# A change to a kernel

A Trainium2 kernel in raw Bass. Each change is traced through the code before it is run; then its result is given, and at the end why.

## The inputs

From the reference program:

~~~python
kernel_name = 'mk_vit_tower_d1_tok_img1024_r4_467c8d'
~~~

The reference program's inputs, by name, type and shape:

~~~text
x: float32 [64, 3, 224, 224]
L0_tok_W: float32 [256, 768]
L0_tok_b: float32 [256]
L0_attn_Wq: float32 [256, 256]
L0_attn_Wk: float32 [256, 256]
L0_attn_Wv: float32 [256, 256]
L0_attn_Wu: float32 [256, 256]
L0_attn_Wo: float32 [256, 256]
L0_ffn_input_patterns: float32 [2048, 256]
L0_ffn_process_input_weights: float32 [1024, 2048]
L0_ffn_process_values: float32 [1024, 128]
L0_ffn_output_input_weights: float32 [2048, 128]
L0_ffn_output_patterns: float32 [2048, 256]
~~~

## The kernel

This version passes the check below. Parts that the changes do not touch are left out, as marked.

~~~python
from contextlib import ExitStack
import numpy as np
import concourse.bass as bass
from concourse import mybir
F32 = mybir.dt.float32
F32R = mybir.dt.float32r
I32 = mybir.dt.int32
I16 = mybir.dt.int16
BF16 = mybir.dt.bfloat16
ALU = mybir.AluOpType
ACT = mybir.ActivationFunctionType
AX = mybir.AxisListType
P = 128
# ... lines 14 to 18 left out
KEY_ROUNDS = 8
PAIR = 2
# ... lines 21 to 31 left out
        self.cols = self.width // self.patch
# ... lines 33 to 40 left out
        self.n_proc, self.d_pv = process_v.shape
# ... lines 42 to 46 left out
class Weights:
    def __init__(self, nc, kept, ctx, s):
        def sb(name, shape, dt):
            return ctx.enter_context(nc.sbuf_tensor(name, shape, dt))
        self.ident = kept.enter_context(nc.sbuf_tensor("ident", [P, P], F32))
        self.acts = kept.enter_context(nc.sbuf_tensor("acts", [P, s.images * s.in_tiles], F32))
        self.head_mask = sb("head_mask", [P, P], F32)
        self.bias = sb("bias", [P, s.halves], F32)
# ... lines 55 to 58 left out
class Pixels:
    SLOTS = 6
    QUARTER = 32
# ... lines 62 to 71 left out
    def load(self, eng, p, j, c, n):
        s, slot, rows = self.s, self.slot(j, c), self.QUARTER // PAIR
        first = ((p * PAIR + n) * s.chans + c) * s.rows - self.BEFORE
        for g in range(4):
            at = g * self.QUARTER + n * rows
# ... lines 77 to 83 left out
def tower(nc, s, w, loaded_pixels, tok_w, tok_b, pos, mats, patterns, h2_dram):
    with ExitStack() as ctx:
        def sb(name, shape, dt=F32):
            return ctx.enter_context(nc.sbuf_tensor(name, shape, dt))
        def sem(name):
            return ctx.enter_context(nc.semaphore(name))
        T, D, T2 = s.tile, s.dim, s.ptok
        HALF_W = s.cols // 2
        CHANS, QUARTER = s.chans, Pixels.QUARTER
        FFN_BANKS = 4
        FFN = s.in_tiles
# ... lines 95 to 128 left out
        fb = [ctx.enter_context(nc.psum_tensor(f"ffn{b}", [P, 512], F32)) for b in range(FFN_BANKS)]
        h2_stored = [sem(f"h2_stored{n}") for n in range(2)]
        tok_in, pat_in, bias_in, bias_made = sem("tok_in"), sem("pat_in"), sem("bias_in"), sem("bias_made")
        mats_in = [sem(f"{n}_in") for n in "qkvuo"]
        consts, kv_cleared = sem("consts_made"), sem("kv_cleared")
        summed, averaged, centred = sem("rows_summed"), sem("rows_averaged"), sem("weights_centred")
        wt_turned, wt_high, wt_low = sem("wt_turned"), sem("wt_high"), sem("wt_low")
# ... lines 136 to 140 left out
        for m in range(5):
            for d in range(s.halves):
                dst = w.wo if m == 4 else w.qkvu
                at = 0 if m == 4 else m * D
# ... lines 145 to 153 left out
        tok_done, h_turned = sem("tok_done"), sem("h_turned")
        q_done, kvu_done, kv_done = sem("q_done"), sem("kvu_done"), sem("kv_done")
        heads_done, g_turned, wo_done = sem("heads_done"), sem("g_turned"), sem("wo_done")
        x2_turned, ffn_done = sem("x2_turned"), sem("ffn_done")
        patch_high, h_t_made, h_copied, q_made = sem("patch_high"), sem("h_t_made"), sem("h_copied"), sem("q_made")
        k_made, tanh_made, squares_made = sem("k_made"), sem("tanh_made"), sem("squares_made")
        g_high, x2_high, gelu_done = sem("g_high"), sem("x2_high"), sem("gelu_done")
        pixels_turned, newton_step, scale_made = sem("pixels_turned"), sem("newton_step"), sem("scale_made")
        patch_low, h_low, stats_made, moments_made = sem("patch_low"), sem("h_low"), sem("stats_made"), sem("moments_made")
        v_made, gate_made, kv_masked, head_sq_made = sem("v_made"), sem("gate_made"), sem("kv_masked"), sem("head_sq_made")
        heads_gated, g_made, g_low, h2_made = sem("heads_gated"), sem("g_made"), sem("g_low"), sem("h2_made")
        x2_made, x2_low, sums_kept = sem("x2_made"), sem("x2_low"), sem("sums_kept")
        pool_step, rstd_made, rstd2_made = sem("pool_step"), sem("rstd_made"), sem("rstd2_made")
# ... lines 167 to 171 left out
        def tok_cols(img, t):
            at = img * s.tokens + t * T
# ... lines 174 to 176 left out
        HALF_P = P // 2
# ... lines 178 to 180 left out
        waited = {e.engine: sem(f"waited_{n}") for n, e in (("pe", nc.tensor), ("dve", nc.vector), ("pool", nc.gpsimd))}
# ... lines 182 to 188 left out
        def run_pair(steps, i, j, before=True, after=True, later=True):
# ... lines 190 to 232 left out
        def _(sp):
            def load(p, j):
                for c in range(CHANS):
                    sp.wait_ge(pixels_turned, CHANS * (p - 2) + c + 1)
                    for n in range(PAIR):
                        loaded_pixels.load(sp, p, j, c, n)
            def store(i, j):
                p = 2 * i + j
                sp.wait_ge(h2_made, 2 * p + 2)
                for n in range(PAIR):
                    at = p * PAIR + n
# ... lines 244 to 247 left out
            for e in range(s.halves):
                for h in range(2):
                    rows = tok_w[e * P:(e + 1) * P].rearrange("e (g h x) -> h e g x", h=2, g=4)
                    sp.dma_start(tok_nat[:, e, h].rearrange("p (g x) -> p g x", g=4), rows[h]).then_inc(tok_in, 16)
            for c in range(CHANS):
                loaded_pixels.load(sp, 0, 0, c, 0)
            sp.dma_start(pat_nat[:], patterns.rearrange("(t p) d -> p t d", p=P)).then_inc(pat_in, 16)
# ... lines 255 to 266 left out
            for j in range(2):
                sp.wait_ge(h2_stored[j], 16 * 2 * PAIR * s.quads)
        @block.tensor
        def _(pe):
            def turn_weights(n):
                kind, src, _ = groups[n]
# ... lines 273 to 336 left out
            def kvu_proj(i, j, n):
# ... lines 338 to 346 left out
                at = (1 + mat) * D
# ... lines 348 to 355 left out
            def kv_prod(i, j, _):
# ... lines 357 to 359 left out
                for img in range(PAIR):
                    for m in range(s.halves):
                        at = (img * s.halves + m) * HALF_P
                        for t in range(2):
                            for u in range(2):
                                cols = slice(m * P + u * HALF_P, m * P + (u + 1) * HALF_P)
# ... lines 366 to 393 left out
            def wo(i, j, _):
                p = 2 * i + j
                pe.wait_ge(g_low, 2 * p + 2)
                for img in range(PAIR):
                    for t in range(2):
                        n = 0
                        for d in range(s.halves):
                            for a, b in passes(*g_ts, *w.wo):
                                last = pe.matmul(gb[TURN_H[img]][0:T, t * D:(t + 1) * D], a[:, d, tok_cols(img, t)],
# ... lines 403 to 425 left out
        def _(act):
            def weights_high(n):
                _, src, (hi, _) = groups[n]
                act.wait_ge(wt_turned, n + 1)
                act.activation(hi, fb[n % FFN_BANKS][:, 0:P * len(src)], ACT.Copy).then_inc(wt_high, 1)
            def start():
# ... lines 432 to 435 left out
                with nc.allow_non_contiguous_dma("256 words of bias and position"):
# ... lines 437 to 448 left out
            def split_pixels(p, j, ks):
# ... lines 450 to 452 left out
                act.activation(patch_part(patch[0], ks), turned_pixels(ks), ACT.Copy).then_inc(patch_high, 1)
            def tok(i, j):
                p = 2 * i + j
                since(act, kvu_done, 6 * p)
                for m in range(s.halves):
                    act.wait_ge(tok_done, 2 * p + m + 1)
                    act.activation(h_ts[0][:, m], gb[TOK[m]][:, 0:T2], ACT.Identity, bias=w.bias[:, m:m + 1])
                    act.activation(h_t[:, m], gb[TOK[m]][:, 0:T2], ACT.Identity,
                                   bias=w.bias[:, m:m + 1]).then_inc(h_t_made, 1)
            def copy_h(i, j):
                p = 2 * i + j
                since(act, h2_made, 2 * p)
                for img in range(PAIR):
                    act.wait_ge(h_turned, 2 * p + img + 1)
                    act.activation(flat(h[:, img]), gb[2 + img][0:T, :], ACT.Copy).then_inc(h_copied, 1)
            def q_relu(i, j, _):
                p = 2 * i + j
                since(act, heads_done, 2 * p)
                for m in range(s.halves):
                    act.wait_ge(q_done, 2 * p + m + 1)
                    act.activation(q_t[:, m], gb[m][:, 0:T2], ACT.Relu, scale=s.head ** -0.5).then_inc(q_made, 1)
            def k_relu_or_tanh(i, j, n):
                p = 2 * i + j
                img, mat = divmod(n, 3)
                if mat == 0:
                    since(act, kv_done, p)
                    act.wait_ge(kvu_done, 6 * p + n + 1)
                    act.activation(flat(k[:, img]), gb[(2, 1)[img]][0:T, :], ACT.Relu,
                                   scale=s.head ** -0.5).then_inc(k_made, 1)
                if mat == 2:
# ... lines 483 to 485 left out
                    for t in range(2):
                        last = act.activation(gate[:, img, t], gb[(0, 3)[img]][0:T, t * D:(t + 1) * D], ACT.Tanh,
                                              scale=rstd_half[:, 2 * img + t:2 * img + t + 1])
                    last.then_inc(tanh_made, 1)
            def squares(i, j, _):
                p = 2 * i + j
                since(act, x2_turned, 2 * p)
                for img in range(PAIR):
                    act.wait_ge(heads_done, 2 * p + img + 1)
                    for t in range(2):
                        last = act.activation(work[:, img, t], gb[(2, 0)[img]][0:T, t * D:(t + 1) * D], ACT.Square,
                                              scale=rstd[:, 0, 2 * img + t:2 * img + t + 1])
                    last.then_inc(squares_made, 1)
            def high(p, turned, used, per, banks, dst, made):
                since(act, used, per * p)
                for m in range(s.halves):
                    act.wait_ge(turned, 2 * p + m + 1)
                    act.activation(dst[:, m], gb[banks[m]][:, 0:T2], ACT.Copy).then_inc(made, 1)
            def gelu(p, par, f):
# ... lines 505 to 507 left out
                for img in range(PAIR):
                    cols = fb[f % FFN_BANKS][:, img * s.tokens:(img + 1) * s.tokens]
                    at = img * FFN + f
                    last = act.activation(cols, cols, ACT.Gelu, accum_out=gelu_sum[:, par, at:at + 1])
# ... lines 512 to 520 left out
        def _(dve):
            def weights_low(n):
                _, src, (hi, lo) = groups[n]
                dve.wait_ge(wt_high, n + 1)
                dve.tensor_tensor(lo, fb[n % FFN_BANKS][:, 0:P * len(src)], view(hi), ALU.subtract).then_inc(wt_low, 1)
            def centre(m):
                dve.wait_ge(mats_in[m], 16)
                dve.reduce_sum(row_mean[:, m], mat_nat[:, m], axis=AX.X).then_inc(summed, 1)
                dve.wait_ge(summed, m + 1)
                dve.tensor_scalar(row_mean[:, m], row_mean[:, m], 1.0 / D, None, ALU.mult).then_inc(averaged, 1)
                dve.wait_ge(averaged, m + 1)
                for e in range(s.halves):
                    last = dve.tensor_scalar(mat_nat[:, m, e], mat_nat[:, m, e], row_mean[:, m, e:e + 1], None,
                                             ALU.subtract)
                last.then_inc(centred, 1)
            def start():
# ... lines 537 to 543 left out
                dve.tensor_tensor(w.bias[:], bias_nat[:, 0], bias_nat[:, 1], ALU.add).then_inc(bias_made, 1)
# ... lines 545 to 561 left out
            def split_pixels(p, j, ks):
                dve.wait_ge(patch_high, s.ksubs * p + ks + 1)
                dve.tensor_tensor(patch_part(patch[1], ks), turned_pixels(ks), view(patch_part(patch[0], ks)),
                                  ALU.subtract).then_inc(patch_low, 1)
            def tok(i, j):
                p = 2 * i + j
                for m in range(s.halves):
                    dve.wait_ge(h_t_made, 2 * p + m + 1)
                    dve.tensor_tensor(h_ts[1][:, m], h_t[:, m], view(h_ts[0][:, m]), ALU.subtract).then_inc(h_low, 1)
# ... lines 571 to 585 left out
            def v_or_gate(i, j, n):
                p = 2 * i + j
                img, mat = divmod(n, 3)
                if mat == 1:
# ... lines 590 to 592 left out
                    dve.tensor_tensor(v[:, img], gb[(3, 2)[img]][0:T, :].rearrange("p (t d) -> p t d", t=2),
                                      rstd_sq[:, 2 * img:2 * img + 2].unsqueeze(2).to_broadcast([T, 2, D]),
                                      ALU.mult).then_inc(v_made, 1)
                if mat == 2:
                    dve.wait_ge(tanh_made, 2 * p + img + 1)
                    dve.scalar_tensor_tensor(flat(gate[:, img]), flat(gate[:, img]), 1.0, gb[(0, 3)[img]][0:T, :],
                                             ALU.add, ALU.mult).then_inc(gate_made, 1)
            def mask_kv(i, j, _):
# ... lines 601 to 607 left out
                for u in range(2):
                    last = dve.tensor_tensor(kv[half_p(u)].rearrange("p i m d -> p (i m) d")[:, :, half_p(u)],
                                             gb[1][half_p(u), 0:n * HALF_P].rearrange("p (n d) -> p n d", n=n),
                                             w.head_mask[half_p(u), half_p(u)].unsqueeze(1).to_broadcast([HALF_P, n, HALF_P]),
                                             ALU.mult)
                last.then_inc(kv_masked, 1)
            def head_scales(p):
                steps = 0
                x, y, xy = (t[:].rearrange("t i h -> t (i h)") for t in (head_sq, head_scale, newton))
                def after(instruction):
                    nonlocal steps
                    steps += 1
                    instruction.then_inc(newton_step, 1)
                    dve.wait_ge(newton_step, NEWTON_STEPS * p + steps)
                dve.wait_ge(head_sq_made, 2 * p + 2)
                after(dve.tensor_scalar(x, x, 1.0 / s.head, NORM_EPS ** 2, ALU.mult, ALU.max))
                after(dve.tensor_scalar(y.bitcast(I32), x.bitcast(I32), -0.5, float(0x5F3759DF), ALU.mult, ALU.add))
                for _ in range(3):
                    after(dve.tensor_tensor(xy, x, y, ALU.mult))
                    after(dve.scalar_tensor_tensor(xy, xy, -0.5, y, ALU.mult, ALU.mult))
                    after(dve.scalar_tensor_tensor(y, xy, 1.5, y, ALU.add, ALU.mult))
                by_tile = head_scale[:].rearrange("t i (g h) -> t (i g) h", g=2)
                dve.tensor_tensor(by_tile, by_tile, rstd_sq_half[:].unsqueeze(2).to_broadcast([T, 2 * PAIR, HEADS]),
                                  ALU.mult).then_inc(scale_made, 1)
                assert steps == NEWTON_STEPS
            def norm_and_gate(i, j, _):
                p = 2 * i + j
                for img in range(PAIR):
                    dve.wait_ge(squares_made, 2 * p + img + 1)
                    dve.tensor_tensor(flat(gate[:, img]), gb[(2, 0)[img]][0:T, :], flat(gate[:, img]),
                                      ALU.mult).then_inc(heads_gated, 1)
                    dve.reduce_sum(head_sq[:, img], work[:, img].rearrange("p t (h d) -> p (t h) d", d=s.head),
                                   axis=AX.X).then_inc(head_sq_made, 1)
# ... lines 641 to 643 left out
                for img in range(PAIR):
                    dve.tensor_tensor(work[:, img].rearrange("p t (h d) -> p (t h) d", d=s.head),
                                      gate[:, img].rearrange("p t (h d) -> p (t h) d", d=s.head),
                                      head_scale[:, img].unsqueeze(2).to_broadcast([T, 2 * HEADS, s.head]),
                                      ALU.mult).then_inc(g_made, 1)
            def low(p, high_made, banks, dst, made):
                for m in range(s.halves):
                    dve.wait_ge(high_made, 2 * p + m + 1)
                    dve.tensor_tensor(dst[1][:, m], gb[banks[m]][:, 0:T2], view(dst[0][:, m]),
                                      ALU.subtract).then_inc(made, 1)
            def residual(i, j, _):
# ... lines 655 to 657 left out
                for img in range(PAIR):
                    dve.wait_ge(wo_done, 2 * p + img + 1)
                    dve.tensor_tensor(flat(h2[:, j, img]), flat(h[:, img]), gb[TURN_H[img]][0:T, :],
                                      ALU.add).then_inc(h2_made, 1)
# ... lines 662 to 666 left out
            def normalise(i, j, _):
                p = 2 * i + j
                dve.wait_ge(rstd2_made, p + 1)
                for img in range(PAIR):
                    for t in range(2):
                        g = 2 * img + t
                        last = dve.tensor_scalar(work[:, img, t], h2[:, j, img, t], moments[:, 1, g, 0:1],
                                                 rstd[:, 1, g:g + 1], ALU.subtract, ALU.mult)
# ... lines 675 to 688 left out
        def _(pool):
            STEPS = 4
            pool.memset(w.ident[:], 0.0).then_inc(consts, 1)
            pool.memset(w.head_mask[:], 1.0).then_inc(consts, 1)
            pool.wait_ge(consts, 2)
            pool.affine_select(out=w.ident[:], in_=w.ident[:], compare_op=ALU.not_equal, fill=1.0, base=0,
# ... lines 695 to 706 left out
            def power(p, which, n):
                pool.tensor_scalar(rstd[:, which], moments[:, which, :, 1], LN_EPS, None,
                                   ALU.add).then_inc(pool_step, 1)
                pool.wait_ge(pool_step, STEPS * p + n)
                return pool.tensor_tensor(rstd[:, which], rstd[:, which], minus_half[:], ALU.pow)
            def rstd_of_h(i, j):
# ... lines 713 to 716 left out
                pool.tensor_scalar(rstd_half[:], rstd[:, 0], 0.5, None, ALU.mult)
                pool.tensor_tensor(rstd_sq[:], rstd[:, 0], rstd[:, 0], ALU.mult).then_inc(pool_step, 1)
                apart(pool, pool_step, STEPS * p + 4)
                pool.tensor_scalar(rstd_sq_half[:], rstd_sq[:], 0.5, None, ALU.mult).then_inc(rstd_made, 1)
# ... lines 721 to 727 left out
def route(nc, s, w, process_w, process_v, output_w, output_p, search_steps, h2_dram, out):
    with ExitStack() as ctx:
        def sb(name, shape, dt=F32):
            return ctx.enter_context(nc.sbuf_tensor(name, shape, dt))
        def sem(name):
            return ctx.enter_context(nc.semaphore(name))
        B, D = s.images, s.dim
        IN_T, PROC_T, OUT_T = s.in_tiles, s.n_proc // P, s.n_out // P
        assert 2 * B == P and IN_T == OUT_T and s.k_in == s.k_out
        HALF = s.n_in // 2
        HALF_T = IN_T // 2
        ROUNDS = KEY_ROUNDS
# ... lines 740 to 746 stand in the diff
        wide = sb("wide", [P, HALF])
        sure = sb("sure", [P, HALF])
        ties = sb("ties", [P, HALF])
        NARROW = s.n_proc // 2
        narrow = sb("narrow", [P, NARROW])
        left = sb("left", [P, NARROW])
        ranked = sb("ranked", [P, s.k_proc])
        ranked_t = sb("ranked_t", [s.k_proc, P])
        least = sb("least", [P, s.k_proc + 1])
        chosen_t = sb("chosen_t", [P, HALF_T * P])
        word = sb("word", [P, HALF], I16)
        low_word = sb("low_word", [P, HALF], I16)
        reached = [chosen_t[:].bitcast(BF16)[:, n * HALF:(n + 1) * HALF] for n in range(2)]
        SHARED_AT = 5 * HALF // 8
        reached_too = sb("reached_too", [P, 2 * HALF - SHARED_AT], BF16)
        TOKENS = s.tokens // 2
        CHUNK = 7
        CHUNKS = TOKENS // CHUNK
        EARLY = 4
        h2_early = sb("h2_early", [P, EARLY, CHUNK * D])
        in_nat = process_nat[:].rearrange("p a b -> p (a b)")[:, 0:2 * CHUNK * D]
        in_turned = process_t[:].rearrange("p a b -> p (a b)")[:, 0:(CHUNKS - EARLY - 2) * CHUNK * D]
        homes = [h2_early[:], in_nat.rearrange("p (n y) -> p n y", n=2),
                 in_turned.rearrange("p (n y) -> p n y", n=CHUNKS - EARLY - 2)]
        assert CHUNK * CHUNKS == TOKENS and sum(home.shape[1] for home in homes) == CHUNKS
        def h2_home(g):
            for n, home in enumerate(homes):
                if g < home.shape[1]:
# ... lines 775 to 783 stand in the diff
        steps = sb("steps", [P, (ROUNDS + 1) * 6])
        same_image = sb("same_image", [P, P])
        other_half = sb("other_half", [P, P])
        tried = sb("tried", [P, 5])
        ahead = sb("ahead", [P, 5])
        blank = sb("blank", [P, 12])
        numbers = sb("numbers", [P, 12], F32R)
        count, signs, offset = (numbers[:, n:n + 4] for n in (0, 4, 8))
        image_sum = sb("image_sum", [P, P], F32R)
        image_minus_half = sb("image_minus_half", [P, P], F32R)
# ... lines 794 to 801 stand in the diff
        prod = [ctx.enter_context(nc.psum_tensor(f"rp{b}", [P, 512], F32)) for b in range(4)]
        process_in = [sem(f"process_in{n}") for n in range(2)]
        small_in, steps_in, masks_made, turned, copied = sem("small_in"), sem("steps_in"), sem("masks_made"), sem("turned"), sem("copied")
        acts_turned, wide_made, chosen = sem("acts_turned"), sem("wide_made"), sem("chosen")
        words_made, tried_made, numbers_made, counted, counted_too = sem("words_made"), sem("tried_made"), sem("numbers_made"), sem("counted"), sem("counted_too")
        summed, ahead_made, judged = sem("summed"), sem("ahead_made"), sem("judged")
        tie_step, ties_counted, ties_placed = sem("tie_step"), sem("ties_counted"), sem("ties_placed")
# ... lines 809 to 815 stand in the diff
        tables = [(r, 4 * c) for r in range(PROC_T) for c in range(IN_T // 4)]
        fills = len(tables)
        out_fills = OUT_T // 4
        def half_rows(n):
            return slice(n * B, (n + 1) * B)
        def by_token(ap):
            return ap.rearrange("p (t d) -> p t d", d=D)
        def to_all(ap):
            return ap.unsqueeze(1).to_broadcast([P, CHUNK, D])
        block = ctx.enter_context(nc.Block())
        @block.sync
        def _(sp):
            sp.dma_start(steps[:], search_steps).then_inc(steps_in, 16)
            for r in range(2):
                sp.dma_start(process_nat[:, r], process_w[r * P:(r + 1) * P, :]).then_inc(process_in[r], 16)
            for r in range(2, PROC_T):
# ... lines 832 to 838 stand in the diff
            for g in range(CHUNKS):
                n, at = h2_home(g)
                if at == 0 and n == 1:
                    sp.wait_ge(turned, fills)
                if at == 0 and n == 2:
                    sp.wait_ge(product, 1)
                sp.dma_start(homes[n][:, at], rows(h2_dram, g)).then_inc(h2_in[n], 16)
            for g in range(CHUNKS):
                n, at = h2_home(g)
                sp.wait_ge(added, g + 1)
                sp.dma_start(rows(out, g), homes[n][:, at]).then_inc(out_stored[g % 4], 16)
            for n in range(4):
                sp.wait_ge(out_stored[n], 16 * len(range(n, CHUNKS, 4)))
        @block.gpsimd
        def _(pool):
            pool.memset(other_half[:], 0.0).then_inc(masks_made, 1)
            pool.wait_ge(masks_made, 1)
            pool.affine_select(out=other_half[:], in_=other_half[:], compare_op=ALU.not_equal, fill=1.0, base=B,
                               pattern=[[-1, P]], channel_multiplier=1).then_inc(masks_made, 1)
            pool.wait_ge(masks_made, 2)
            pool.tensor_tensor(same_image[:], other_half[:], w.ident[:], ALU.add).then_inc(masks_made, 1)
            pool.wait_ge(masks_made, 3)
            pool.affine_select(out=same_image[:], in_=same_image[:], compare_op=ALU.not_equal, fill=1.0, base=-B,
                               pattern=[[-1, P]], channel_multiplier=1).then_inc(masks_made, 1)
            pool.memset(blank[:], 0.0).then_inc(masks_made, 1)
# ... lines 864 to 870 stand in the diff
                last = pe.transpose(turn[t // 4][:, (t % 4) * P:(t % 4 + 1) * P], w.acts[:, t * P:(t + 1) * P],
# ... lines 872 to 878 stand in the diff
                if f >= 4:
                    pe.wait_ge(copied, f - 3)
                for e in range(4):
                    last = pe.transpose(prod[f % 4][:, e * P:(e + 1) * P],
                                        process_nat[:, r % 2, (first + e) * P:(first + e + 1) * P], w.ident[:])
                last.then_inc(turned, 1)
            def sum_halves(n):
                tally = tallies[n % 2][:, 0:4]
                if n == 0:
                    pe.wait_ge(numbers_made, 1)
                if n >= 2:
                    pe.wait_ge(judged, n - 1)
                pe.matmul(tally, image_sum[:], offset, start=True, stop=False)
                pe.wait_ge(counted_too, n + 1)
                pe.matmul(tally, image_minus_half[:], signs, start=False, stop=False)
                pe.wait_ge(counted, n + 1)
# ... lines 895 to 902 stand in the diff
                    for t in range(4 * n, 4 * n + 4):
                        last = pe.transpose(turn[n][:, t % 4 * P:(t % 4 + 1) * P], src[:, t * P:(t + 1) * P], w.ident[:])
                    last.then_inc(chosen_turned, 1)
            def chosen_product(outs, tiles, weights, done):
                half = tiles // 2
                order = sorted(range(tiles), key=lambda t: t % half // 4)
                for n, t in enumerate(order):
                    u, at = divmod(t, half)
                    if n % 8 == 0:
                        pe.wait_ge(chosen_kept, done + n // 8 + 1)
                    for v, out in enumerate(outs):
                        last = pe.matmul(out, chosen_t[:, at * P + u * B:at * P + (u + 1) * B], weights(t, v),
                                         start=n == 0, stop=n == tiles - 1)
                return last
# ... lines 917 to 923 left out
            turn_chosen(wide, 2, 0)
            chosen_product([prod[0][half_rows(v), :] for v in range(2)], IN_T,
                           lambda t, v: process_t[:, t, v * NARROW:(v + 1) * NARROW], 0).then_inc(product, 1)
            pe.wait_ge(small_in, 48)
            pe.wait_ge(result, 1)
            assert out_fills == 4
            for f in range(out_fills):
                for e in range(4):
                    last = pe.transpose(prod[f][:, e * P:(e + 1) * P], output_nat[:, 4 * f + e, :], w.ident[:])
                last.then_inc(turned, 1)
            pe.wait_ge(ranks_found, 1)
            pe.transpose(turn[0][0:s.k_proc, 0:P], ranked[:], w.ident[:]).then_inc(ranks_turned, 1)
            pe.wait_ge(ranks_swapped, 1)
            pe.transpose(turn[1][:, 0:s.k_proc], ranked_t[:], w.ident[0:s.k_proc, 0:s.k_proc]).then_inc(ranks_turned, 1)
# ... lines 938 to 946 stand in the diff
                    at = u * HALF + n * 512
                    last = pe.matmul(prod[n][half_rows(u), :], small_t[:], output_t[:, at:at + 512],
                                     start=True, stop=True)
                last.then_inc(output_product, 1)
            for n in range(STAGE, 2 * STAGE):
                sum_halves(n)
            place_ties(3)
            turn_chosen(wide, 2, 3)
            for n in range(HALF_T):
                if n % 4 == 0:
                    pe.wait_ge(chosen_kept, 4 + n // 4 + 1)
                for u in range(2):
# ... lines 959 to 965 stand in the diff
                                 start=n == 0, stop=n == 1)
            last.then_inc(spread, 1)
        @block.scalar
        def _(act):
            for n in range(2):
                act.wait_ge(acts_turned, n + 1)
                last = act.activation(wide[:, n * 512:(n + 1) * 512], turn[n][:], ACT.Copy, scale=1.0 / s.tokens)
            last.then_inc(wide_made, 1)
            def count_too(n, search):
                act.wait_ge(tried_made, n + search + 1)
                if n == 0:
                    act.wait_ge(numbers_made, 1)
                with nc.allow_low_precision(reason="whole numbers up to 1024"):
                    act.activation(reached_too[:, 0:HALF], word[:], ACT.Sign, scale=-1.0, bias=tried[:, 4:5],
# ... lines 980 to 993 stand in the diff
                count_too(n, n // ROUNDS)
                if n >= 1:
                    copy_table(2 * n - 2)
                    copy_table(2 * n - 1)
            copy_table(fills - 2)
            copy_table(fills - 1)
            def keep_chosen(banks, done):
# ... lines 1001 to 1006 stand in the diff
            for f in range(out_fills):
                act.wait_ge(turned, fills + f + 1)
                act.activation(output_t[:, f * 512:(f + 1) * 512], prod[f][:], ACT.Copy).then_inc(copied, 1)
            act.wait_ge(ranks_turned, 1)
            for u in range(2):
                last = act.activation(ranked_t[:, half_rows(u)], turn[0][0:s.k_proc, half_rows(1 - u)], ACT.Copy)
# ... lines 1013 to 1033 stand in the diff
            def after(semaphore, instruction):
                signalled[semaphore] = signalled.get(semaphore, 0) + 1
                instruction.then_inc(semaphore, 1)
                dve.wait_ge(semaphore, signalled[semaphore])
            def look_through(search):
                dve.tensor_scalar(tried[:], steps[:, 0:5], float(LOWEST), None, ALU.add).then_inc(tried_made, 1)
                dve.wait_ge(tried_made, search * (ROUNDS + 1) + 1)
                def try_three(search, r):
                    n, at = search * ROUNDS + r, 6 * r
                    if n == 0:
                        dve.wait_ge(numbers_made, 1)
                    with nc.allow_low_precision(reason="whole numbers up to 1024"):
                        for m, cols in enumerate((HALF, SHARED_AT)):
                            last = dve.tensor_scalar(reached[m][:, 0:cols], word[:, 0:cols], tried[:, 1 + m:2 + m],
                                                     0.0, ALU.is_ge, ALU.add, accum_out=count[:, m:m + 1])
                        last.then_inc(counted, 1)
                    dve.tensor_scalar(ahead[:], steps[:, at + 6:at + 11], tried[:, 0:1], None,
                                      ALU.add).then_inc(ahead_made, 1)
                    dve.wait_ge(summed, n + 1)
                    dve.tensor_scalar(passed[:], tallies[n % 2][:, 0:3], float(s.k_in), 0.0, ALU.is_ge, ALU.add,
                                      accum_out=found[:]).then_inc(judged, 1)
                    dve.wait_ge(ahead_made, n + 1)
                    dve.wait_ge(judged, n + 1)
                    dve.scalar_tensor_tensor(tried[:], found[:].to_broadcast([P, 5]), steps[:, at + 5:at + 6],
                                             ahead[:], ALU.mult, ALU.add).then_inc(tried_made, 1)
                    dve.wait_ge(tried_made, n + search + 2)
                for r in range(ROUNDS):
# ... lines 1061 to 1074 stand in the diff
                after(tie_step, dve.tensor_scalar(mask, bits, 31, 0x7FFFFFFF, ALU.arith_shift_right, ALU.bitwise_and))
                after(tie_step, dve.scalar_tensor_tensor(key, mask, 0x8000, bits, ALU.bitwise_xor, ALU.bitwise_xor))
                words = key.bitcast(I16).rearrange("p (n w) -> p n w", w=2)
                dve.tensor_copy(low_word[:], words[:, :, 0])
                after(tie_step, dve.tensor_copy(word[:], words[:, :, 1]))
                look_through(2 * stage - 2)
                after(tie_step, dve.tensor_scalar(sure[:], word[:], tried[:, 0:1], 65536.0, ALU.subtract, ALU.mult))
                after(tie_step, dve.tensor_tensor(ties[:], sure[:], low_word[:], ALU.add))
# ... lines 1083 to 1091 stand in the diff
            wide_top_k(1)
            dve.wait_ge(result, 1)
            src = narrow[:]
            for r in range(s.k_proc // 8):
                eight = ranked[:, 8 * r:8 * r + 8]
                if r == s.k_proc // 8 - 1:
                    dve.max(eight, src).then_inc(ranks_found, 1)
                else:
                    after(taken, dve.max(eight, src))
                    after(taken, dve.match_replace(out=left[:], in_to_replace=eight, in_values=src, imm_value=NEVER))
                src = left[:]
            k, other = s.k_proc, turn[1]
            dve.wait_ge(ranks_turned, 2)
            after(tie_step, dve.tensor_tensor(peak[:], ranked[:, 0:1], other[:, 0:1], ALU.max))
            dve.tensor_scalar(peak[:], peak[:], -1.0, None, ALU.mult).then_inc(softmax, 1)
# ... lines 1107 to 1123 stand in the diff
                n, at = h2_home(g)
                dve.wait_ge(h2_in[n], 16 * homes[n].shape[1])
                dve.tensor_tensor(by_token(homes[n][:, at]), by_token(homes[n][:, at]), to_all(prod[0][:, 0:D]),
                                  ALU.add).then_inc(added, 1)
def vit_tower_kernel(nc, x, tok_w, tok_b, wq, wk, wv, wu, wo, patterns, process_w, process_v,
                     output_w, output_p, pos, search_steps, out):
    s = Shapes(x, tok_w, wq, patterns, process_w, process_v, output_w)
    h2_dram = nc.dram_tensor("h2_dram", [s.images, s.tokens, s.dim], F32, kind="Internal").ap()
    with ExitStack() as kept:
        with ExitStack() as ctx:
            w = Weights(nc, kept, ctx, s)
            loaded_pixels = Pixels(nc, ctx, s, x)
            tower(nc, s, w, loaded_pixels, tok_w, tok_b, pos, (wq, wk, wv, wu, wo), patterns, h2_dram)
        route(nc, s, w, process_w, process_v, output_w, output_p, search_steps, h2_dram.rearrange("n t d -> (n t) d"),
# ... lines 1138 to 1141 left out
def position_table(dim):
# ... lines 1143 to 1145 left out
    return np.stack([np.sin(angle), np.cos(angle)], axis=1).reshape(-1).astype(np.float32)
def search_steps():
    size = 4.0 ** np.arange(KEY_ROUNDS - 1, -1, -1)
    rounds = np.stack([0 * size, size, 2 * size, 2 * size - 0.5, 3 * size - 0.5, size], axis=1)
    return np.tile(np.append(rounds.reshape(-1), np.zeros(6)), (P, 1)).astype(np.float32)
def kernel(**inputs):
# ... lines 1152 to 1157 left out
    for name in _INS:
        a = _np.ascontiguousarray(inputs[name])
        arrays[f"in_{name}_dram"] = a
        args.append(nc.dram_tensor(f"in_{name}_dram", a.shape, _mybir.dt.from_np(a.dtype), kind="ExternalInput").ap())
    dim = inputs["L0_tok_W"].shape[0]
# ... lines 1163 to 1166 left out
    n, _, height, width = inputs["x"].shape
    shape = (n, (height // 16) * (width // 16), dim)
    args.append(nc.dram_tensor("out_dram", shape, F32, kind="ExternalOutput").ap())
# ... lines 1170 to 1172 left out
~~~

## The check

Each version is built for the chip and then run in the instruction-level simulator with its race detector on. The run must end, and the outputs must be finite and agree with the reference within bounds. A version can fail by a data race, a semaphore race, a deadlock, NaN or inf, wrong values, a read of memory that it has not written, or a refusal by the build. The simulator fills memory that was never written with NaN and refuses most reads of bytes that still belong to an earlier tile.

## Change 1, to the kernel above

~~~diff
--- before.py
+++ after.py
@@ -740,7 +740,7 @@
         STAGE = 2 * ROUNDS
         process_nat = sb("process_nat", [P, 2, s.n_in])
         process_t = sb("process_t", [P, IN_T, s.n_proc])
-        values = sb("values", [P, PROC_T, s.d_pv + 1])
+        values = sb("values", [P, PROC_T, s.d_pv])
         output_nat = sb("output_nat", [P, OUT_T, s.d_pv])
         output_t = sb("output_t", [P, s.n_out])
         out_pat = sb("out_pat", [P, OUT_T, D])
@@ -775,9 +775,9 @@
                     return n, g
                 g -= home.shape[1]
         peak = sb("peak", [P, 1])
-        total = sb("total", [B, 1])
+        total = sb("total", [P, 1])
+        weight_sum = sb("weight_sum", [P, 1])
         kth = sb("kth", [P, 1])
-        small = sb("small", [B, s.d_pv])
         small_t = sb("small_t", [P, B])
         routed = [sb(f"routed_{n}", [P, D], F32R) for n in ("hi", "lo")]
         both_halves = sb("both_halves", [P, B, 2], F32R)
@@ -794,8 +794,10 @@
         passed = sb("passed", [P, 3])
         found = sb("found", [P, 1])
         quota = sb("quota", [P, 1])
-        n_ties = sb("n_ties", [P, 1])
-        n_sure = sb("n_sure", [P, 1])
+        tie_share = sb("tie_share", [P, P])
+        image_ties = sb("image_ties", [P, P], F32R)
+        n_ties = sb("n_ties", [P, 2], F32R)
+        tie_signs = sb("tie_signs", [P, 2], F32R)
         turn = [ctx.enter_context(nc.psum_tensor(f"rt{b}", [P, 512], F32)) for b in range(3)]
         sums = ctx.enter_context(nc.psum_tensor("sums", [P, 512], F32))
         tallies = [sums, turn[2]]
@@ -809,7 +811,8 @@
         taken, softmax = sem("taken"), sem("softmax")
         ranks_found, ranks_turned, ranks_swapped = sem("ranks_found"), sem("ranks_turned"), sem("ranks_swapped")
         chosen_turned, chosen_kept, product, result = sem("chosen_turned"), sem("chosen_kept"), sem("product"), sem("result")
-        output_product = sem("output_product")
+        output_product, weights_summed = sem("output_product"), sem("weights_summed")
+        signs_counted, kth_found = sem("signs_counted"), sem("kth_found")
         h2_in = [sem(f"h2_in{n}") for n in range(3)]
         routed_low = sem("routed_low")
         spread, added, out_stored = sem("spread"), sem("added"), [sem(f"out_stored{n}") for n in range(4)]
@@ -832,7 +835,7 @@
                 sp.wait_ge(turned, (r - 1) * (IN_T // 4))
                 sp.dma_start(process_nat[:, r % 2], process_w[r * P:(r + 1) * P, :]).then_inc(process_in[r % 2], 16)
             sp.dma_start(output_nat[:], output_w.rearrange("(t p) d -> p t d", p=P)).then_inc(small_in, 16)
-            sp.dma_start(values[:, :, 0:s.d_pv], process_v.rearrange("(t p) d -> p t d", p=P)).then_inc(small_in, 16)
+            sp.dma_start(values[:], process_v.rearrange("(t p) d -> p t d", p=P)).then_inc(small_in, 16)
             sp.dma_start(out_pat[:], output_p.rearrange("(t p) d -> p t d", p=P)).then_inc(small_in, 16)
             def rows(dram, g):
                 return dram.rearrange("(p t) d -> p (t d)", t=TOKENS)[:, g * CHUNK * D:(g + 1) * CHUNK * D]
@@ -864,7 +867,9 @@
             pool.wait_ge(masks_made, 5)
             pool.memset(blank[:, 9:10], (HALF - SHARED_AT) / 2)
             pool.memset(blank[:, 10:11], HALF / 2).then_inc(masks_made, 1)
-            pool.memset(values[:, :, s.d_pv:], 1.0).then_inc(masks_made, 1)
+            pool.tensor_scalar(tie_share[:], same_image[:], -0.5, None, ALU.mult).then_inc(masks_made, 1)
+            pool.wait_ge(masks_made, 7)
+            pool.tensor_tensor(tie_share[:], tie_share[:], other_half[:], ALU.add).then_inc(masks_made, 1)
         @block.tensor
         def _(pe):
             for t in range(HALF_T):
@@ -872,7 +877,7 @@
                                     w.ident[:])
                 if t % 4 == 3:
                     last.then_inc(acts_turned, 1)
-            pe.wait_ge(masks_made, 7)
+            pe.wait_ge(masks_made, 8)
             def turn_table(f):
                 r, first = tables[f]
                 pe.wait_ge(process_in[r % 2], 16 * (r // 2 + 1))
@@ -895,8 +900,9 @@
                 pe.matmul(tally, image_sum[:], count, start=False, stop=True).then_inc(summed, 1)
             def place_ties(stage):
                 pe.wait_ge(ties_counted, stage)
-                pe.matmul(sums[:, 3:4], other_half[:], n_ties[:], start=True, stop=True)
-                pe.matmul(sums[:, 4:5], same_image[:], n_sure[:], start=True, stop=True).then_inc(ties_placed, 1)
+                pe.wait_ge(signs_counted, stage)
+                pe.matmul(sums[:, 6:8], image_minus_half[:], tie_signs[:], start=True, stop=False)
+                pe.matmul(sums[:, 6:8], image_ties[:], n_ties[:], start=False, stop=True).then_inc(ties_placed, 1)
             def turn_chosen(src, banks, done):
                 for n in range(banks):
                     pe.wait_ge(chosen, done + n + 1)
@@ -938,9 +944,14 @@
             place_ties(2)
             turn_chosen(narrow, 1, 2)
             pe.wait_ge(copied, fills + out_fills)
-            chosen_product([prod[2][0:B, 0:s.d_pv + 1]], PROC_T, lambda t, v: values[:, t, :], 2).then_inc(product, 1)
-            pe.wait_ge(result, 2)
-            pe.transpose(turn[1][:, 0:B], small[:], w.ident[0:B, 0:B]).then_inc(chosen_turned, 1)
+            pe.wait_ge(chosen_kept, 3)
+            for t in range(PROC_T):
+                u, at = divmod(t, PROC_T // 2)
+                last = pe.matmul(prod[2][:, 0:B], values[:, t, :], chosen_t[:, at * P + u * B:at * P + (u + 1) * B],
+                                 start=t == 0, stop=t == PROC_T - 1)
+            last.then_inc(product, 1)
+            pe.wait_ge(weights_summed, 1)
+            pe.matmul(prod[3][:, 0:1], same_image[:], weight_sum[:], start=True, stop=True).then_inc(weights_summed, 1)
             pe.wait_ge(chosen_kept, 4)
             for n in range(2):
                 for u in range(2):
@@ -959,7 +970,7 @@
                     last = pe.matmul(prod[2][half_rows(u), 0:D], chosen_t[:, n * P + u * B:n * P + (u + 1) * B],
                                      out_pat[:, u * HALF_T + n, :], start=n == 0, stop=n == HALF_T - 1)
             last.then_inc(product, 1)
-            pe.wait_ge(result, 4)
+            pe.wait_ge(result, 2)
             pe.wait_ge(routed_low, 1)
             for n, part in enumerate(routed):
                 last = pe.matmul(prod[0][:, 0:D], both_halves[:].rearrange("p b u -> p (b u)"), part[:],
@@ -980,14 +991,21 @@
                                    accum_out=signs[:, 2:3])
                     act.activation(reached_too[:, HALF:], word[:, SHARED_AT:], ACT.Sign, scale=-1.0,
                                    bias=tried[:, 3:4], accum_out=signs[:, 1:2]).then_inc(counted_too, 1)
+            def count_tie_signs(src, kth):
+                with nc.allow_low_precision(reason="whole numbers up to 1024"):
+                    act.activation(reached_too[:, 0:src.shape[1]], src, ACT.Sign, scale=-1.0, bias=kth,
+                                   accum_out=tie_signs[:, 0:1]).then_inc(signs_counted, 1)
             def copy_table(f):
                 r, first = tables[f]
                 act.wait_ge(turned, f + 1)
                 act.activation(process_t[:, first:first + 4, r * P:(r + 1) * P],
                                prod[f % 4][:].rearrange("p (e j) -> p e j", e=4), ACT.Copy).then_inc(copied, 1)
-            act.wait_ge(masks_made, 7)
+            act.wait_ge(masks_made, 8)
+            act.activation(image_ties[:], tie_share[:], ACT.Copy)
             act.activation(image_sum[:], same_image[:], ACT.Copy)
             act.activation(image_minus_half[:], same_image[:], ACT.Copy, scale=-0.5)
+            act.activation(n_ties[:], blank[:, 0:2], ACT.Copy)
+            act.activation(tie_signs[:], blank[:, 0:2], ACT.Copy)
             act.activation(numbers[:], blank[:], ACT.Copy).then_inc(numbers_made, 1)
             act.activation(both_halves[:], same_image[:, 0:B].unsqueeze(2).to_broadcast([P, B, 2]), ACT.Copy)
             for n in range(STAGE):
@@ -1001,6 +1019,8 @@
                 for n in range(banks):
                     act.wait_ge(chosen_turned, done + n + 1)
                     act.activation(chosen_t[:, n * 512:(n + 1) * 512], turn[n][:], ACT.Copy).then_inc(chosen_kept, 1)
+            act.wait_ge(tried_made, 2 * (ROUNDS + 1))
+            count_tie_signs(ties[:], tried[:, 0:1])
             keep_chosen(2, 0)
             act.wait_ge(product, 1)
             act.activation(narrow[:], prod[0][:], ACT.Gelu).then_inc(result, 1)
@@ -1013,21 +1033,24 @@
             last.then_inc(ranks_swapped, 1)
             act.wait_ge(softmax, 1)
             act.activation(left[:], narrow[:], ACT.Exp, bias=peak[:]).then_inc(softmax, 1)
+            act.wait_ge(kth_found, 1)
+            count_tie_signs(narrow[:], kth[:])
             keep_chosen(1, 2)
+            act.wait_ge(product, 2)
+            act.activation(small_t[:], prod[2][:, 0:B], ACT.Copy).then_inc(chosen_kept, 1)
             act.wait_ge(softmax, 3)
-            act.activation(small[:], prod[2][0:B, 0:s.d_pv], ACT.Copy, scale=total[:]).then_inc(result, 1)
-            act.wait_ge(chosen_turned, 4)
-            act.activation(small_t[:], turn[1][:, 0:B], ACT.Copy).then_inc(chosen_kept, 1)
             for n in range(2):
                 act.wait_ge(output_product, n + 1)
-                last = act.activation(wide[:, n * 512:(n + 1) * 512], prod[n][:], ACT.Gelu)
+                last = act.activation(wide[:, n * 512:(n + 1) * 512], prod[n][:], ACT.Gelu, scale=total[:])
             last.then_inc(wide_made, 1)
             for search in (2, 3):
                 for n in range(ROUNDS):
                     count_too(search * ROUNDS + n, search)
-            keep_chosen(2, 4)
+            act.wait_ge(tried_made, 4 * (ROUNDS + 1))
+            count_tie_signs(ties[:], tried[:, 0:1])
+            keep_chosen(2, 3)
             act.wait_ge(product, 3)
-            act.activation(routed[0][:], prod[2][:, 0:D], ACT.Copy).then_inc(result, 2)
+            act.activation(routed[0][:], prod[2][:, 0:D], ACT.Copy).then_inc(result, 1)
         @block.vector
         def _(dve):
             signalled = {}
@@ -1061,14 +1084,14 @@
                     try_three(search, r)
             def count_ties(src, kth, is_tie, number, k):
                 places = chosen_t[:, 0:src.shape[1]]
-                after(tie_step, dve.tensor_scalar(is_tie, src, kth, 0.0, ALU.is_gt, ALU.add, accum_out=n_sure[:]))
-                dve.tensor_scalar(is_tie, src, kth, 0.0, ALU.is_equal, ALU.add,
-                                  accum_out=n_ties[:]).then_inc(ties_counted, 1)
+                with nc.allow_low_precision(reason="whole numbers up to 1024"):
+                    dve.tensor_scalar(is_tie, src, kth, 0.0, ALU.is_equal, ALU.add,
+                                      accum_out=n_ties[:, 0:1]).then_inc(ties_counted, 1)
                 dve.wait_ge(ties_counted, number)
                 after(tie_step, dve.tensor_tensor_scan(places, is_tie, is_tie, 0.0, ALU.add, ALU.max))
                 dve.wait_ge(ties_placed, number)
-                after(tie_step, dve.tensor_scalar(quota[:], sums[:, 4:5], -1.0, float(k), ALU.mult, ALU.add))
-                after(tie_step, dve.tensor_tensor(quota[:], quota[:], sums[:, 3:4], ALU.subtract))
+                after(tie_step, dve.tensor_scalar(quota[:], sums[:, 6:7], -1.0, float(k - src.shape[1]),
+                                                  ALU.mult, ALU.add))
             def wide_top_k(stage):
                 dve.wait_ge(wide_made, stage)
                 bits, mask, key = wide[:].bitcast(I32), ties[:].bitcast(I32), sure[:].bitcast(I32)
@@ -1083,9 +1106,10 @@
                 after(tie_step, dve.tensor_scalar(word[:], ties[:], float(LOWEST), float(-LOWEST - 1), ALU.max, ALU.min))
                 look_through(2 * stage - 1)
                 count_ties(ties[:], tried[:, 0:1], sure[:], 2 * stage - 1, s.k_in)
-                after(tie_step, dve.scalar_tensor_tensor(ties[:], chosen_t[:], quota[:], ties[:], ALU.is_le, ALU.add))
                 for n in range(2):
                     cols = slice(n * 512, (n + 1) * 512)
+                    after(tie_step, dve.scalar_tensor_tensor(ties[:, cols], chosen_t[:, cols], quota[:], ties[:, cols],
+                                                             ALU.is_le, ALU.add))
                     dve.scalar_tensor_tensor(wide[:, cols], ties[:, cols], tried[:, 0:1], wide[:, cols],
                                              ALU.is_gt, ALU.mult).then_inc(chosen, 1)
             dve.wait_ge(steps_in, 16)
@@ -1107,17 +1131,20 @@
             dve.tensor_tensor(least[:, 0:k - 1], ranked[:, 0:k - 1], other[:, 0:k - 1][:, ::-1], ALU.min)
             dve.tensor_copy(least[:, k - 1:k], ranked[:, k - 1:k])
             after(tie_step, dve.tensor_copy(least[:, k:k + 1], other[:, k - 1:k]))
-            after(tie_step, dve.reduce_max(kth[:], least[:], axis=AX.X))
+            dve.reduce_max(kth[:], least[:], axis=AX.X).then_inc(kth_found, 1)
+            dve.wait_ge(kth_found, 1)
             is_tie, kept = ties[:, 0:NARROW], sure[:, 0:NARROW]
             count_ties(narrow[:], kth[:], is_tie, 2, k)
             after(tie_step, dve.scalar_tensor_tensor(kept, chosen_t[:, 0:NARROW], quota[:], is_tie, ALU.is_le, ALU.mult))
             after(tie_step, dve.scalar_tensor_tensor(kept, narrow[:], kth[:], kept, ALU.is_gt, ALU.add))
             dve.wait_ge(softmax, 2)
             dve.tensor_tensor(narrow[:], left[:], kept, ALU.mult).then_inc(chosen, 1)
-            dve.wait_ge(product, 2)
-            dve.reciprocal(total[:], prod[2][0:B, s.d_pv:s.d_pv + 1]).then_inc(softmax, 1)
+            dve.wait_ge(chosen, 3)
+            dve.reduce_sum(weight_sum[:], narrow[:], axis=AX.X).then_inc(weights_summed, 1)
+            dve.wait_ge(weights_summed, 2)
+            dve.reciprocal(total[:], prod[3][:, 0:1]).then_inc(softmax, 1)
             wide_top_k(2)
-            dve.wait_ge(result, 4)
+            dve.wait_ge(result, 2)
             dve.tensor_tensor(routed[1][:], prod[2][:, 0:D], view(routed[0][:]), ALU.subtract).then_inc(routed_low, 1)
             dve.wait_ge(spread, 1)
             for g in range(CHUNKS):
~~~

### Trace

1. The diff by hunk.
 - `values` loses its ones column.
 - `total` grows to [P,1]. `weight_sum` is new and `small` goes.
 - `n_sure` goes. `tie_share`, `image_ties` (F32R) and `tie_signs` [P,2] F32R are new, and `n_ties` grows to [P,2] F32R.
 - New semaphores: `weights_summed`, `signs_counted`, `kth_found`.
 - The DMA fills all of `values`.
 - The pool builds `tie_share`; `masks_made` ends at 8.
 - `place_ties` accumulates into `sums[:, 6:8]`.
 - The value product goes transposed to `prod[2][:, 0:B]`, and a weight sum goes to `prod[3][:, 0:1]`.
 - ACT adds `count_tie_signs`, copies `small_t` directly, and scales the Gelu by `total`. `keep_chosen(2, 3)` replaces (2, 4), and the `result` targets shrink.
 - DVE: new quota, split `ties` update, `kth_found`, `reduce_sum`.

2. Shapes. `prod[0][:]` fills `narrow`, so NARROW = 512, n_proc = 1024, PROC_T = 8. HALF = 1024 and B = 64. The output transposes fill `prod[f][:, e*P...]` on 128 partitions from d_pv columns, so d_pv = 128. `small` frees 512 B while `tie_share` and `image_ties` take 512 B each, so growth is small.

3. Pool masks. Increments: memset 1, select 2, add 3, select 4, blank memset 5, blank[10:11] 6, `tie_share` multiply 7, subtotal with `other_half` 8. The multiply reads `same_image` after `wait_ge(masks_made, 5)`, and the add follows `wait_ge(masks_made, 7)`. PE and ACT wait for 8. The old memset of the ones column had brought the seventh count, and its column no longer exists. Both operands are in SBUF, legal for GpSimd.

4. Do the initial values of the F32R pairs exist before use? ACT copies `blank[:, 0:2]` (zeros) into `n_ties` and `tie_signs` ahead of the copy that increments `numbers_made`; the Trainium skill describes ScalarE as strict FIFO. DVE waits `numbers_made` at n = 0 before it ever writes `n_ties[:, 0:1]`; PE also waits there before `place_ties(1)`, which covers `image_ties` too. Column 1 stays zero. Both accumulations stand inside `allow_low_precision`.

5. Arithmetic of `place_ties`. Per image N = 2*src.shape[1] = gt + eq + lt. `Sign(kth - x)` sums to lt - gt. Through `image_minus_half` this gives (gt - lt)/2. `tie_share` is -0.5*same_image + other_half, giving -eq/2 plus the other half's ties for the upper partitions. So `sums[:,6]` = gt - N/2 + other ties. Quota = -sums + (k - src.shape[1]) = k - gt - other ties, the old value. Weights 0.5 and -0.5 and counts up to 1024 are small. Does this rely on Sign(0) = 0? Yes; the Trainium skill gives ±0 a per-function special result without naming it for Sign. Were it +1, a single tie at the threshold would raise the quota by 0.5, and `is_le` on whole ranks would be unchanged; a sign function giving 0 is the natural meaning.

6. Accumulation bits and bank `sums`. The two matmuls into 6:8 use start True then False, with no other group open: every tally group ended before `ties_counted`. DVE's last tally reads (n=14 in `sums`, n=15 in `turn[2]`) also precede `ties_counted`. After stage 2, n=16 writes `sums`; PE first passed `turn_chosen(narrow, 1, 2)`, which waits chosen 3, after the quota read. No two engines meet in the bank.

7. ACT `count_tie_signs(ties, tried)` first trip: `tried_made` is 9 per search, so 18 marks the end of search 1, exactly `2 * (ROUNDS + 1)`. Could DVE alter `ties` meanwhile? It writes `sure` and `chosen_t`, then waits `ties_placed` 1, which needs PE to pass `signs_counted` 1. Only then does it write `ties`; `tried` changes later still. Last trip: 36 = 4*9, same chain. Middle trip: `kth_found` 1 follows `reduce_max`; `narrow` is overwritten only after `ties_placed` 2, hence after `signs_counted` 2. `tie_signs` is rewritten only after the previous `ties_placed`. Widths 1024 and 512 fit `reached_too` at 1408.

8. Split `ties` update. After n=0, chosen 1 lets PE transpose and ACT overwrite `chosen_t[:, 0:512]` while DVE reads `chosen_t[:, 512:1024]` for n=1. The ranges are disjoint, and ACT's second write needs chosen 2. The n=0 read finished under `after`. That closes the overlap newly allowed.

9. Transposed product. PE waits `chosen_kept` 3, then for t = 0..7: t=0 u=0 at=0, t=3 at=3, t=4 u=1 at=0, t=7 at=3. Column blocks of 64 at `at*P + u*B` match the old indexing. lhsT `values[:, t, :]` is [128,128], rhs [128,64], output `prod[2][:, 0:64]`, which is directly `small_t`. `small_in` 48 covers `values`; `copied` fills+4 frees the banks.

10. Normalisation. `narrow` is written with chosen 3, DVE waits 3, then `reduce_sum` gives `weights_summed` 1. PE multiplies by `same_image`, adding both halves on every partition, giving 2. DVE takes the reciprocal from `prod[3]`, softmax 3. ACT waits softmax 3 before the Gelu with `scale=total[:]`. Output rows are u*B + image, matching `total`. Scaling after the linear product equals scaling before it. Each increment of the shared semaphore is ordered by a wait.

11. The removed `dve.wait_ge(product, 2)` protected `chosen_t`, reused as `reached` in the next search. `weights_summed` 2 comes from a later PE matmul, and the Trainium skill says matmuls complete in program order, so those reads have ended.

12. Counts. `chosen_turned`: 1,2 | 3 | 4,5; `keep_chosen(2,3)` waits 4,5. `chosen_kept`: 1,2 | 3 | 4 (`small_t`) | 5,6; PE waits 4, then 5 and 6. `product`: 1,2,3. `result`: narrow 1, routed 2; PE and DVE wait 2.

13. Deadlock check around the middle: ACT Exp gives softmax 2, then awaits `kth_found`, which DVE gives without softmax 2. PE's `place_ties(2)` awaits DVE and ACT, both free. ACT keeps chosen 3, PE multiplies, ACT copies `small_t`, PE sums weights independently, DVE gives softmax 3. No cycle. PE rewrites `prod[2]` only after `chosen_kept` 4, and `prod[3]` is not written again.

14. Weighing: counts, values and lifetimes agree. The riskiest new access is ACT's read of `ties` beside DVE's tie work, closed by `pe.wait_ge(signs_counted, stage)` ahead of `ties_placed`. The remaining doubt is Sign at zero and builder rules on F32R accumulators. The forecast is a pass.

Verdict before the run: it passes the check (chance of passing: 88 in 100).

### Result

The version passed the check.

## Why change 1 passed

A near version failed with a data race:

~~~text
PsumBankConflict: PSUM bank conflict (core 0): DVE READ(sums) and the earlier PE WRITE(sums) both use PSUM bank 3, partitions 0-31, and nothing orders them: the earlier instruction is PE instruction #9544 and engine DVE is only synchronized with PE instructions through #9539.
Prior Instruction I-5349 :  PE Matmult wait:S[judged]>=15 out=[dt.float32@sums_set:[[512, 128], [1, 4]]] in=[dt.float32r@numbers_set+8:[[12, 128], [1, 4]], dt.float32r@image_sum_set:[[128, 128], [1, 128]]] start_tensor_calc=True stop_tensor_calc=False tile_size=(128, 128) tile_position=(0, 0) 
[cut]
~~~

From that version to this one:

~~~diff
--- before.py
+++ after.py
@@ -952,5 +952,5 @@
             last.then_inc(product, 1)
             pe.wait_ge(weights_summed, 1)
-            pe.matmul(sums[:, 5:6], same_image[:], weight_sum[:], start=True, stop=True).then_inc(weights_summed, 1)
+            pe.matmul(prod[3][:, 0:1], same_image[:], weight_sum[:], start=True, stop=True).then_inc(weights_summed, 1)
             pe.wait_ge(chosen_kept, 4)
             for n in range(2):
@@ -1143,5 +1143,5 @@
             dve.reduce_sum(weight_sum[:], narrow[:], axis=AX.X).then_inc(weights_summed, 1)
             dve.wait_ge(weights_summed, 2)
-            dve.reciprocal(total[:], sums[:, 5:6]).then_inc(softmax, 1)
+            dve.reciprocal(total[:], prod[3][:, 0:1]).then_inc(softmax, 1)
             wide_top_k(2)
             dve.wait_ge(result, 2)
~~~

The place most easily broken is the weight sum, which DVE reads while PE runs ahead. PE's `pe.matmul(prod[3][:, 0:1], same_image[:], weight_sum[:], ...)` is followed by a wait for `chosen_kept` 4 and four output-product matmuls. Next comes the first matmul of `sum_halves(16)`, which writes `sums[:, 0:4]` and waits only for `judged` 15. ACT gives `chosen_kept` 4 before its `wait_ge(softmax, 3)`, so nothing makes PE wait for the reciprocal.

The near version put the weight sum in `sums[:, 5:6]`. Its message names a DVE read of `sums` against PE #9544, with DVE synchronized through #9539. The weight sum plus five matmuls gives that distance, and `wait:S[judged]>=15` fits n = 16. The message does not print the DVE instruction; the reciprocal is the likely one.

The deciding rule is in the message and in the Trainium skill's PSUM page: two engines on one bank and quadrant must be ordered, whatever the columns. With `dve.reciprocal(total[:], prod[3][:, 0:1])` the read lies in a bank that PE does not write again. `pe.wait_ge(copied, fills + out_fills)` orders ACT's earlier reads of it. The stage 2 quota read of `sums` stays safe, because PE waits for `chosen` 3 before it reaches n = 16.

On a chip. No chip run of this version is shown, and a pass in the simulator leaves that open.

The trace in hindsight. The forecast was right. Step 13 decided it with "`prod[3]` is not written again", and step 6 showed why the n = 16 write to `sums` meets no pending DVE read of the quota.

Recounted: `masks_made` 8, `tried_made` 18 and 36, `reached_too` 1408 wide, `chosen_kept` 6, `product` 3, `result` 2.

Step 5 rested on Sign giving 0 at 0, which is a guess. The pass shows only that the simulator's values stay within the bounds. The builder's acceptance of the F32R accumulators is settled.

To carry over. When a small PSUM result is added beside a running tally, find the next matmul into that bank after the producer. Check that it waits for the reader, since disjoint columns do not separate two engines.
